# Rescheduling of the final layer norm around the late shared blocks, and of the mask conversion in the routing prologue

A Trainium2 kernel in raw Bass, reviewed for correctness before it was run.

## The reference

~~~python
import numpy as np
import jax
import jax.numpy as jnp
def _softmax(x, axis=-1):
    return jax.nn.softmax(x, axis=axis)
def _gelu(x):
    return jax.nn.gelu(x, approximate=True)
def _silu(x):
    return jax.nn.silu(x)
def _sigmoid(x):
    return jax.nn.sigmoid(x)
def _layernorm(x, axis=-1, eps=1e-05):
    m = jnp.mean(x, axis=axis, keepdims=True)
    v = jnp.var(x, axis=axis, keepdims=True)
    return (x - m) / jnp.sqrt(v + eps)
def _scatter_add(tgt, idx, src, axis=0):
    return tgt.at[idx].add(src)
def _segment_sum(src, seg, n):
    return jax.ops.segment_sum(src, seg, n)
kernel_name = 'mk_seq_postln_d1_jaxref_r4_80aa3b'
def setup_inputs(seed: int=0):
    np.random.seed(seed)
    _w = jnp.asarray
    def _L0_attn_setup():
        import jax, jax.numpy as jnp
        import numpy as np
        GROUP = 64
        MAX_REL = 32
        def _silu(x):
            return x * jax.nn.sigmoid(x)
        def _ln(x, w, b, eps=1e-05):
            m = x.mean(-1, keepdims=True)
            v = ((x - m) ** 2).mean(-1, keepdims=True)
            return (x - m) / jnp.sqrt(v + eps) * w + b
        def _rope(x):
            n, d = (x.shape[-2], x.shape[-1])
            half = d // 2
            pos = jnp.arange(n, dtype=x.dtype)
            inv_freq = 10000.0 ** (-jnp.arange(half, dtype=x.dtype) / half)
            sinusoid = pos[:, None] * inv_freq[None, :]
            sin, cos = (jnp.sin(sinusoid), jnp.cos(sinusoid))
            x1, x2 = (x[..., :half], x[..., half:])
            return jnp.concatenate([x1 * cos - x2 * sin, x2 * cos + x1 * sin], axis=-1)
        key = jax.random.key(seed)
        ks = jax.random.split(key, 8)
        B, N, D, QK, H = (4, 1024, 256, 64, 512)
        s = 0.02
        return {'x': jax.random.normal(ks[0], (B, N, D), dtype=jnp.float32), 'ln1_w': jnp.ones((D,), jnp.float32), 'ln1_b': jnp.zeros((D,), jnp.float32), 'Wqk': jax.random.normal(ks[1], (QK, D), jnp.float32) * s, 'bqk': jnp.zeros((QK,), jnp.float32), 'Wv': jax.random.normal(ks[2], (H, D), jnp.float32) * s, 'bv': jnp.zeros((H,), jnp.float32), 'Wg': jax.random.normal(ks[3], (H, D), jnp.float32) * s, 'bg': jnp.zeros((H,), jnp.float32), 'Wo': jax.random.normal(ks[4], (D, H), jnp.float32) * s, 'bo': jnp.zeros((D,), jnp.float32), 'ln2_w': jnp.ones((D,), jnp.float32), 'ln2_b': jnp.zeros((D,), jnp.float32), 'gamma': jax.random.normal(ks[5], (4, QK), jnp.float32) * 0.02, 'beta': jnp.zeros((4, QK), jnp.float32), 'pos_emb': jax.random.normal(ks[6], (2 * MAX_REL + 1,), jnp.float32)}
    _L0_attn_in = _L0_attn_setup()
    def _L0_ffn_setup():
        import jax, jax.numpy as jnp
        import numpy as np
        import math
        N_EMBD = 256
        HIDDEN = 4 * N_EMBD
        N_EXPERTS = 8
        TOP_K = 2
        B, T = (4, 512)
        def new_gelu(x):
            c = math.sqrt(2.0 / math.pi)
            return 0.5 * x * (1.0 + jnp.tanh(c * (x + 0.044715 * x * x * x)))
        def _moe_forward(x, Wfc_s, bfc_s, Wproj_s, bproj_s, Wr, Wfc, bfc, Wproj, bproj):
            Bb, Tt, C = x.shape
            xf = x.reshape(Bb * Tt, C)
            N = Bb * Tt
            shared = new_gelu(xf @ Wfc_s + bfc_s) @ Wproj_s + bproj_s
            logits = xf @ Wr
            probs = jax.nn.softmax(logits, axis=-1)
            topk_p, topk_i = jax.lax.top_k(probs, TOP_K)
            topk_p = topk_p / jnp.sum(topk_p, axis=-1, keepdims=True)
            gate = jnp.zeros((N, N_EXPERTS), dtype=xf.dtype)
            gate = gate.at[jnp.arange(N)[:, None], topk_i].add(topk_p)
            routed = jnp.zeros_like(xf)
            for e in range(N_EXPERTS):
                h = new_gelu(xf @ Wfc[e] + bfc[e]) @ Wproj[e] + bproj[e]
                routed = routed + h * gate[:, e:e + 1]
            return (shared + routed).reshape(Bb, Tt, C)
        key = jax.random.key(seed)
        ks = jax.random.split(key, 10)
        s = 0.02
        return {'x': jax.random.normal(ks[0], (B, T, N_EMBD), dtype=jnp.float32), 'Wfc_s': jax.random.normal(ks[1], (N_EMBD, HIDDEN), dtype=jnp.float32) * s, 'bfc_s': jnp.zeros((HIDDEN,), dtype=jnp.float32), 'Wproj_s': jax.random.normal(ks[2], (HIDDEN, N_EMBD), dtype=jnp.float32) * s, 'bproj_s': jnp.zeros((N_EMBD,), dtype=jnp.float32), 'Wr': jax.random.normal(ks[3], (N_EMBD, N_EXPERTS), dtype=jnp.float32) * s, 'Wfc': jax.random.normal(ks[4], (N_EXPERTS, N_EMBD, HIDDEN), dtype=jnp.float32) * s, 'bfc': jnp.zeros((N_EXPERTS, HIDDEN), dtype=jnp.float32), 'Wproj': jax.random.normal(ks[5], (N_EXPERTS, HIDDEN, N_EMBD), dtype=jnp.float32) * s, 'bproj': jnp.zeros((N_EXPERTS, N_EMBD), dtype=jnp.float32)}
    _L0_ffn_in = _L0_ffn_setup()
    _d = {'L0_attn_x': _L0_attn_in['x'], 'L0_attn_ln1_w': _L0_attn_in['ln1_w'], 'L0_attn_ln1_b': _L0_attn_in['ln1_b'], 'L0_attn_Wqk': _L0_attn_in['Wqk'], 'L0_attn_bqk': _L0_attn_in['bqk'], 'L0_attn_Wv': _L0_attn_in['Wv'], 'L0_attn_bv': _L0_attn_in['bv'], 'L0_attn_Wg': _L0_attn_in['Wg'], 'L0_attn_bg': _L0_attn_in['bg'], 'L0_attn_Wo': _L0_attn_in['Wo'], 'L0_attn_bo': _L0_attn_in['bo'], 'L0_attn_ln2_w': _L0_attn_in['ln2_w'], 'L0_attn_ln2_b': _L0_attn_in['ln2_b'], 'L0_attn_gamma': _L0_attn_in['gamma'], 'L0_attn_beta': _L0_attn_in['beta'], 'L0_attn_pos_emb': _L0_attn_in['pos_emb'], 'L0_ffn_Wfc_s': _L0_ffn_in['Wfc_s'], 'L0_ffn_bfc_s': _L0_ffn_in['bfc_s'], 'L0_ffn_Wproj_s': _L0_ffn_in['Wproj_s'], 'L0_ffn_bproj_s': _L0_ffn_in['bproj_s'], 'L0_ffn_Wr': _L0_ffn_in['Wr'], 'L0_ffn_Wfc': _L0_ffn_in['Wfc'], 'L0_ffn_bfc': _L0_ffn_in['bfc'], 'L0_ffn_Wproj': _L0_ffn_in['Wproj'], 'L0_ffn_bproj': _L0_ffn_in['bproj']}
    _x0 = _d['L0_attn_x']
    _d['L0_attn_x'] = jax.random.normal(jax.random.fold_in(jax.random.key(seed), 1), (8, 512, 256), dtype=_x0.dtype)
    del _x0
    return _d
def reference(L0_attn_x, L0_attn_ln1_w, L0_attn_ln1_b, L0_attn_Wqk, L0_attn_bqk, L0_attn_Wv, L0_attn_bv, L0_attn_Wg, L0_attn_bg, L0_attn_Wo, L0_attn_bo, L0_attn_ln2_w, L0_attn_ln2_b, L0_attn_gamma, L0_attn_beta, L0_attn_pos_emb, L0_ffn_Wfc_s, L0_ffn_bfc_s, L0_ffn_Wproj_s, L0_ffn_bproj_s, L0_ffn_Wr, L0_ffn_Wfc, L0_ffn_bfc, L0_ffn_Wproj, L0_ffn_bproj):
    def _L0_attn_ref(x, ln1_w, ln1_b, Wqk, bqk, Wv, bv, Wg, bg, Wo, bo, ln2_w, ln2_b, gamma, beta, pos_emb):
        import jax, jax.numpy as jnp
        import numpy as np
        GROUP = 64
        MAX_REL = 32
        def _silu(x):
            return x * jax.nn.sigmoid(x)
        def _ln(x, w, b, eps=1e-05):
            m = x.mean(-1, keepdims=True)
            v = ((x - m) ** 2).mean(-1, keepdims=True)
            return (x - m) / jnp.sqrt(v + eps) * w + b
        def _rope(x):
            n, d = (x.shape[-2], x.shape[-1])
            half = d // 2
            pos = jnp.arange(n, dtype=x.dtype)
            inv_freq = 10000.0 ** (-jnp.arange(half, dtype=x.dtype) / half)
            sinusoid = pos[:, None] * inv_freq[None, :]
            sin, cos = (jnp.sin(sinusoid), jnp.cos(sinusoid))
            x1, x2 = (x[..., :half], x[..., half:])
            return jnp.concatenate([x1 * cos - x2 * sin, x2 * cos + x1 * sin], axis=-1)
        b, n, d = x.shape
        G = GROUP
        x = _ln(x, ln1_w, ln1_b)
        qk = _silu(x @ Wqk.T + bqk)
        v = _silu(x @ Wv.T + bv)
        heads = qk[..., None, :] * gamma + beta
        quad_q, lin_q, quad_k, lin_k = (heads[..., i, :] for i in range(4))
        quad_q, lin_q, quad_k, lin_k = map(_rope, (quad_q, lin_q, quad_k, lin_k))
        g = n // G
        rs = lambda t: t.reshape(b, g, G, t.shape[-1])
        qq, lq, qkk, lk, vg = map(rs, (quad_q, lin_q, quad_k, lin_k, v))
        idx = jnp.arange(G)
        dist = jnp.clip(jnp.abs(idx[:, None] - idx[None, :]), 0, MAX_REL)
        bias = pos_emb[dist]
        quad_att = jnp.einsum('bgid,bgjd->bgij', qq, qkk) / G + bias
        attn = jax.nn.relu(quad_att) ** 2
        quad_out = jnp.einsum('bgij,bgje->bgie', attn, vg)
        lin_kv = jnp.einsum('bgnd,bgne->bde', lk, vg) / n
        lin_out = jnp.einsum('bgnd,bde->bgne', lq, lin_kv)
        qo = quad_out.reshape(b, n, -1)
        lo = lin_out.reshape(b, n, -1)
        gate = _silu(x @ Wg.T + bg)
        out = gate * (qo + lo)
        out = out @ Wo.T + bo
        return _ln(out, ln2_w, ln2_b)
    def _L0_ffn_ref(x, Wfc_s, bfc_s, Wproj_s, bproj_s, Wr, Wfc, bfc, Wproj, bproj):
        import jax, jax.numpy as jnp
        import numpy as np
        import math
        N_EMBD = 256
        HIDDEN = 4 * N_EMBD
        N_EXPERTS = 8
        TOP_K = 2
        B, T = (4, 512)
        def new_gelu(x):
            c = math.sqrt(2.0 / math.pi)
            return 0.5 * x * (1.0 + jnp.tanh(c * (x + 0.044715 * x * x * x)))
        def _moe_forward(x, Wfc_s, bfc_s, Wproj_s, bproj_s, Wr, Wfc, bfc, Wproj, bproj):
            Bb, Tt, C = x.shape
            xf = x.reshape(Bb * Tt, C)
            N = Bb * Tt
            shared = new_gelu(xf @ Wfc_s + bfc_s) @ Wproj_s + bproj_s
            logits = xf @ Wr
            probs = jax.nn.softmax(logits, axis=-1)
            topk_p, topk_i = jax.lax.top_k(probs, TOP_K)
            topk_p = topk_p / jnp.sum(topk_p, axis=-1, keepdims=True)
            gate = jnp.zeros((N, N_EXPERTS), dtype=xf.dtype)
            gate = gate.at[jnp.arange(N)[:, None], topk_i].add(topk_p)
            routed = jnp.zeros_like(xf)
            for e in range(N_EXPERTS):
                h = new_gelu(xf @ Wfc[e] + bfc[e]) @ Wproj[e] + bproj[e]
                routed = routed + h * gate[:, e:e + 1]
            return (shared + routed).reshape(Bb, Tt, C)
        return _moe_forward(x, Wfc_s, bfc_s, Wproj_s, bproj_s, Wr, Wfc, bfc, Wproj, bproj)
    x = L0_attn_x
    x = _layernorm(x + _L0_attn_ref(x, L0_attn_ln1_w, L0_attn_ln1_b, L0_attn_Wqk, L0_attn_bqk, L0_attn_Wv, L0_attn_bv, L0_attn_Wg, L0_attn_bg, L0_attn_Wo, L0_attn_bo, L0_attn_ln2_w, L0_attn_ln2_b, L0_attn_gamma, L0_attn_beta, L0_attn_pos_emb), axis=-1)
    x = _layernorm(x + _L0_ffn_ref(x, L0_ffn_Wfc_s, L0_ffn_bfc_s, L0_ffn_Wproj_s, L0_ffn_bproj_s, L0_ffn_Wr, L0_ffn_Wfc, L0_ffn_bfc, L0_ffn_Wproj, L0_ffn_bproj), axis=-1)
    return x
_drawn_inputs = setup_inputs
def setup_inputs(seed=0):
    import zlib
    import numpy as np
    out = dict(_drawn_inputs(seed))
    spreads = {'L0_attn_ln1_w': (1.0, 0.2),
     'L0_attn_ln1_b': (0.0, 0.1),
     'L0_attn_bqk': (0.0, 2.0),
     'L0_attn_bv': (0.0, 0.1),
     'L0_attn_bg': (0.0, 0.1),
     'L0_attn_bo': (0.0, 0.1),
     'L0_attn_ln2_w': (1.0, 0.2),
     'L0_attn_ln2_b': (0.0, 0.1),
     'L0_attn_beta': (0.0, 0.8),
     'L0_ffn_bfc_s': (0.0, 0.1),
     'L0_ffn_bproj_s': (0.0, 0.1),
     'L0_ffn_bfc': (0.0, 0.323),
     'L0_ffn_bproj': (0.0, 0.1)}
    factors = {'L0_attn_Wqk': 8.0, 'L0_attn_gamma': 8.0}
    for name, (base, spread) in spreads.items():
        noise = np.random.default_rng([zlib.crc32(name.encode()), seed]).standard_normal(out[name].shape)
        drawn = base * np.exp(spread * noise) if base else spread * noise
        out[name] = jnp.asarray(drawn.astype(out[name].dtype))
    for name, factor in factors.items():
        out[name] = (out[name] * factor).astype(out[name].dtype)
    return out
~~~

## The kernel before

This version passed the check below.

Parts that the change does not touch are left out, as marked.

~~~python
from contextlib import ExitStack
import numpy as np
import concourse.bass as bass
from concourse import mybir
F32 = mybir.dt.float32
F32R = mybir.dt.float32r
BF16 = mybir.dt.bfloat16
I32 = mybir.dt.int32
U32 = mybir.dt.uint32
ALU = mybir.AluOpType
ACT = mybir.ActivationFunctionType
AX = mybir.AxisListType.X
P = 128
B, T, D = 8, 512, 256
N = B * T
QK = 64
E = 512
G = 64
MAX_REL = 32
HID = 1024
NE = 8
KD = D // P
KE = E // P
KH = HID // P
TT = T // P
NT = N // P
S = 512
ST = S // P
HS = S // 2
HT = HS // P
SHARED = N // S
FIRST = SHARED - 2
UNITS = (2 * N - NE) // HS + NE
BIG = (UNITS - NE) // 2
SMALL = UNITS - 2 * BIG
ROUTED = BIG + SMALL
assert ROUTED % 2 == 0
SLOTS = UNITS * HS
ROW = D + 2
NOWHERE = float(4 * N)
EPS = 1e-5
RSQRT_SEED = float(0x5F3759DF)
BQK, GQ, GK, BQ, BK, L1W, L1B, BG = 0, 2, 4, 6, 8, 10, 12, 14
NVEC = 18
# ... lines 45 to 82 left out
def moments(nc, link, st, mean, var, tmp):
    part = lambda i: st[:, :, i]
    nc.vector.tensor_tensor(mean, part(1), part(4), ALU.add)
    nc.vector.tensor_tensor(tmp, part(1), part(4), ALU.subtract)
# ... lines 87 to 91 left out
def build(nc, a, out):
    ctx = ExitStack()
    def sem(name):
        return ctx.enter_context(nc.semaphore(name))
    XHL = nc.dram_tensor("x1_parts", (B, P, 2 * KD * T), F32, kind="Internal").ap()
    X1D = nc.dram_tensor("x1_rows", (N, D), F32, kind="Internal").ap()
    XS = nc.dram_tensor("slot_rows", (SLOTS, ROW), F32, kind="Internal").ap()
    YY = nc.dram_tensor("expert_results", (2 * N, D), F32, kind="Internal").ap()
    with ctx:
        keep = lambda n, s, t: ctx.enter_context(nc.sbuf_tensor("k_" + n, s, t))
# ... lines 102 to 106 left out
        SHW = 1 - FIRST % 2
# ... lines 108 to 116 left out
        bank = [ctx.enter_context(nc.psum_tensor(f"bank{i}", [P, 512], F32)) for i in range(8)]
# ... lines 118 to 121 left out
def attention(nc, a, shared):
# ... lines 123 to 128 left out
    with ExitStack() as ctx:
        sb = lambda n, s, t=F32: ctx.enter_context(nc.sbuf_tensor("s_" + n, s, t))
        sem = lambda n: ctx.enter_context(nc.semaphore(n))
        pair = lambda n, s: [sb(n + p, s, F32R) for p in "hl"]
        vec = sb("vec", [P, NVEC])
        rope = sb("rope", [P, 2, T])
# ... lines 135 to 196 left out
        EMPTYINGS = B - 2
        EMPTY_ROWS = SLOTS // P // EMPTYINGS
        assert EMPTY_ROWS * EMPTYINGS * P == SLOTS
        CONSTS = 7
# ... lines 201 to 303 left out
        def _(act):
            copy = lambda o, i: nc.scalar.activation(o, i, ACT.Copy)
            def weights_hi(n):
                act.wait_ge(ld_w[n], 16)
# ... lines 308 to 316 left out
            def expert_chunk(j):
# ... lines 318 to 322 left out
                copy(e_hh[j % 4], e_h[j % 2]).then_inc(hh_rd, 1)
            def beside(*chunks):
                for j in chunks:
                    expert_chunk(j)
            def step(b):
                main, ahead, o, last = stages(b)
                at = lambda n: is_int(b) and b == n
                def keys():
                    act.wait_ge(heads_rd, 2 * b + 2)
# ... lines 332 to 339 left out
                if at(B + 2):
                    beside(7)
                if not is_int(b) or b >= 3:
                    act.wait_ge(lg_mm, b - 2)
# ... lines 344 to 367 left out
                if at(B):
                    beside(0, 1)
                if last:
                    for k in range(KD):
# ... lines 372 to 382 left out
                if at(B):
                    beside(2)
                if at(B + 1):
                    beside(6)
                if last:
                    act.wait_ge(lt_mm, c + 1)
                    copy(lgT[0:NE, :], bank[7][0:NE, :]).then_inc(lt_ev, 1)
                if at(B):
                    beside(3, 4, 5)
            weights_hi(0)
            act.wait_ge(ld_v0, 32)
# ... lines 394 to 398 left out
        def _(dve):
# ... lines 400 to 407 left out
            def stats(tiles, k, wait=None):
                for t, ap in enumerate(tiles):
                    if wait:
                        wait(t)
# ... lines 412 to 422 left out
            def two_rows(dst, src, n, before=0):
# ... lines 424 to 427 left out
                stt(dst, row_h[:, 0:n].bitcast(F32), mask2[:, 0:1], row_t[:, 0:n], ALU.mult, ALU.add).then_inc(tab_rd, 1)
            def beside(*chunks):
                for j in chunks:
                    dve.wait_ge(hh_rd, j + 1)
                    tt(e_hl[j % 4], e_h[j % 2], e_hh[j % 4].bitcast(F32), ALU.subtract).then_inc(hl_rd, 1)
            def step(b):
                main, ahead, o, last = stages(b)
                at = lambda n: is_int(b) and b == n
                c = b - 2
                if last:
# ... lines 438 to 447 left out
                if at(B + 1):
                    beside(3)
                if ahead or last:
                    rstd(0 if ahead else TT, 2 * TT if last else TT)
                if at(B + 1):
                    beside(4)
                if last:
                    need(dve, x1_st, 16 * c)
# ... lines 456 to 458 left out
                if at(B + 1):
                    beside(5)
                if main:
                    for s in range(2):
# ... lines 463 to 471 left out
                if o:
                    yo = [bank[6 + t // 2][:, t % 2 * D:t % 2 * D + D] for t in range(TT)]
                    stats(yo, TT, lambda t: t % 2 or dve.wait_ge(o_mm, 2 * (b - 1) + t // 2 + 1))
                    rstd(TT, 2 * TT)
                    for t in range(TT):
# ... lines 477 to 515 left out
                elif last:
                    if at(B):
                        beside(0, 1)
                    x1_rest()
                    beside(*((2,) if at(B) else (6, 7)))
            dve.wait_ge(ld_x, 16)
            stats([x_in[:, t, :] for t in range(TT)], 0)
# ... lines 523 to 535 left out
            dve.wait_ge(ld_c1, 16)
            for k, c in enumerate((BQ, BK)):
                link(nc.vector.tensor_scalar(offs[:, k, :], rope[:, 0, :], vec[:, c:c + 1], None, ALU.mult))
                link(stt(offs[:, k, :], rope[:, 1, :], vec[:, c + 1:c + 2], offs[:, k, :], ALU.mult, ALU.add))
# ... lines 540 to 556 left out
        def _(pe):
# ... lines 558 to 578 left out
            def proj(j):
                pe.wait_ge(hl_rd, j + 1)
                for t in range(TT):
                    out = bank[2 + t // 2][:, t % 2 * D:t % 2 * D + D]
                    cols = slice(t * P, (t + 1) * P)
                    if j == 0:
                        mm(out, ones2[:, :], bpj[SHW][:, :], start=t % 2 == 0, stop=False, skip_group_check=True)
                    for p, (hs, w) in enumerate(((e_hh, 1), (e_hl, 0), (e_hh, 0))):
                        last_i = mm(out, hs[j % 4][:, cols], wpj1[w][:, j, :], start=False, stop=j == KH - 1 and p == 2,
                                    skip_group_check=True)
                last_i.then_inc(pj_mm, 1)
            def beside(*chunks):
                for j in chunks:
                    fc(j)
                    if j >= 2:
                        proj(j - 2)
            def step(b):
                main, ahead, o, last = stages(b)
                c = b - 2
                at = lambda n: is_int(b) and b == n
                if at(B + 2):
                    fc(KH - 1)
# ... lines 601 to 681 left out
                if at(B):
                    beside(0, 1)
                if last:
                    pe.wait_ge(x1_rd, c + 1)
# ... lines 686 to 704 left out
                if at(B):
                    beside(2)
                if at(B + 1):
                    beside(6)
                if last:
                    if at(2):
# ... lines 711 to 721 left out
                if at(B):
                    beside(3, 4, 5)
                if at(B + 2):
                    for j in (5, 6, 7):
# ... lines 726 to 731 left out
STEP_LINKS = 33
SMALL_LINKS = 3
BLOCK_LINKS = 11
def experts(nc, a, out, shared):
# ... lines 736 to 740 left out
    with ExitStack() as ctx:
        sb = lambda n, s, t=F32: ctx.enter_context(nc.sbuf_tensor("s_" + n, s, t))
        sem = lambda n: ctx.enter_context(nc.semaphore(n))
        SHW = shared["SHW"]
# ... lines 745 to 752 left out
        RING = 4
# ... lines 754 to 761 left out
        PAIRS = len(pairs)
# ... lines 763 to 765 left out
        cnt = sb("cnt", [P, 8, NT])
        small_t = sb("small", [P, max(NE * MOST, BIG * NE)])
        n_big, n_small, start_big, start_small = (sb(n, [P, NE]) for n in ("n_big", "n_small", "start_big", "start_small"))
        pos = [sb(f"pos{i}", [P, NT], I32) for i in range(2)]
        owner_f = sb("owner_f", [P, ROUTED])
        owner = sb("owner", [P, ROUTED], I32)
        cst = sb("cst", [P, a["route"].shape[1]])
        tri = sb("tri", [P, 2, P])
        trib = sb("trib", [P, 2, P], BF16)
        st = sb("mst", [P, 2 * TT, 6])
        m_now, r_now, var, tmp = (sb(n, [P, 2 * TT]) for n in ("m_now", "r_now", "mvar", "mtmp"))
        half = sb("mhalf", [P, 2 * TT], I32)
        mean, rs = sb("mmean", [P, NT]), sb("mrs", [P, NT])
        fcb, yb = [bank[i] for i in (0, 1, 4, 5)], [bank[2:4], bank[6:8]]
        ld_c, ld_rows, ld_rows0 = sem("route_consts_loaded"), sem("rows_loaded"), sem("first_rows_loaded")
        ld_acc = sem("acc_loaded")
        ld_w = [sem(f"expert_{n}_loaded") for n in ("fc", "pj")]
        ld_b, ld_xb, ld_y = [sem(f"expert_biases_loaded{i}") for i in range(2)], sem("slots_loaded"), [sem(f"results_loaded{i}") for i in range(PAIRS)]
        whi_rd = [sem(f"expert_{n}_hi_ready") for n in ("fc", "pj")]
        w_rd, bpj_rd = [sem(f"expert_{n}_split") for n in ("fc", "pj")], sem("expert_bias_split")
        t_mm, xh_rd, xl_rd = sem("slots_transposed"), sem("slots_hi_ready"), sem("slots_lo_ready")
        y_ev, y_out = sem("y_evacuated"), sem("results_scattered")
        cum_rd, tri_rd, st_rd = sem("counts_read"), sem("masks_ready"), sem("statistics_ready")
        meta_rd = sem("slots_meta_ready")
        acc_rd = sem("acc_ready")
        e_rd, both_rd, cum_mm, own_rd = sem("exp_ready"), sem("choices_ready"), sem("counts_product"), sem("owners_ready")
        d_rd, rows_rd = sem("logits_shifted"), sem("rows_ready")
        sent = [sem(f"rows_sent{i}") for i in range(2)]
        dve_own = sem("vector_own2")
        tot_rd, o_rd, o_out = sem("totals_ready"), sem("out_ready"), sem("out_stored")
        yy_rd, all_rd, last_rd = sem("pairs_summed"), sem("rows_summed"), sem("last_row_ready")
        block = ctx.enter_context(nc.Block())
        x1_view = X1D.rearrange("(t p) d -> p t d", p=P)
        xs_view = (XS[0:BIG * S, :].rearrange("(r t p) w -> r p t w", t=ST, p=P),
                   XS[BIG * S:, :].rearrange("(r t p) w -> r p t w", t=HT, p=P))
        yy_view = YY.rearrange("(k t p) d -> k p t d", k=2, p=P)
        out_view = out.rearrange("(b t p) d -> b p t d", b=B, p=P)
        PLAIN = [("fc", j) for j in range(KH)]
        FIRST_T = PLAIN[0:7] + [("T", 0), ("T", 1)] + PLAIN[7:8]
        LATE = range(FIRST + ROUTED, SHARED + ROUTED)
        WITH_T = PLAIN[0:3] + [("T", 0)] + PLAIN[3:5] + [("T", 1)] + PLAIN[5:8]
        def side(r):
            return (r + FIRST) % 2
        def uses(r, i):
            return (r - side(i)) * 16
        def buffer(n, i, r):
            return i if r is not None else side(ROUTED) if late(n) else SHW
        def late(n):
            return is_int(n) and n in LATE
        def pool_splits(r, small):
            return BIG < r <= ROUTED if is_int(r) else small
        PIECES = [("sum", (0, 1)), ("statistics", (0, 1)), ("rstd", (0, 1)), ("statistics", (2, 3)), ("rstd", (2, 3)),
                  ("statistics", (4, 5)), ("rstd", (4, 5)), ("sum", (6,)), ("statistics", (6,)), ("rstd", (6,)),
                  ("sum", (7,)), ("statistics", (7,)), ("rstd", (7,))]
        AFTER = [(-1, 1), (-1, 3), (-1, 4), (-1, 6), (-1, 7), (0, 1), (0, 3), (0, 4), (0, 5), (0, 6)]
        SUMS = {(LATE[-1] + n, j): piece for (n, j), piece in zip(AFTER, PIECES)}
        NORMS = {(LATE[-1] + n, j): b for b, (n, j) in enumerate([(-1, 6), (-1, 7), (0, 1), (0, 3), (0, 5), (0, 6)])}
        POOL_ADDS = (2, 3, 4, 5)
        def order(blocks_fn, engine):
            for n in range(1, FIRST - 1):
                blocks_fn(n, n % 2, PLAIN, 0)
            blocks_fn(FIRST - 1, (FIRST - 1) % 2, FIRST_T, 0, r_next=0)
            blocks_fn(FIRST, side(0), WITH_T, 2, r=0, r_next=1)
            blocks_fn(FIRST + 1, side(1), WITH_T, 0, r=1, r_next=2)
            for first, rounds, small in ((2, (BIG - 3) // 2, False), (BIG + 1, (SMALL - 3) // 2, True)):
                with engine.Fori(0, rounds) as m:
                    for i in range(2):
                        r = m * 2 + first + i
                        blocks_fn(r + FIRST, side(i), WITH_T, 2 * (1 - i), r=r, r_next=r + 1, small=small)
                for r in (first + 2 * rounds, first + 2 * rounds + 1):
                    blocks_fn(r + FIRST, side(r), WITH_T if r < ROUTED - 1 else PLAIN, 2 * (1 - r % 2), r=r, r_next=r + 1)
            for n in LATE:
                blocks_fn(n, n % 2, PLAIN, 0)
        @block.sync
        def _(sp):
            def parts(n, i):
                src = XHL[bass.ds(n, 1)].rearrange("b p (q n) -> (b p) q n", q=2)
                for q, dst in enumerate((xh, xl)):
                    sp.dma_start(dst[i][:, :, :].bitcast(F32).rearrange("p k n -> p (k n)"), src[:, q, :]).then_inc(ld_xT[i], 16)
            sp.dma_start(rows[:, 0:ST, 0:D], x1_view[:, 0:ST, :]).then_inc(ld_rows0, 16)
            sp.dma_start(cst[:, :], a["route"]).then_inc(ld_c, 16)
            sp.dma_start(tri[:, :, :], a["tri"]).then_inc(ld_c, 16)
            sp.dma_start(rows[:, ST:, 0:D], x1_view[:, ST:, :]).then_inc(ld_rows, 16)
            sp.dma_start(acc[:, FIRST * ST:, :], x1_view[:, FIRST * ST:, :]).then_inc(ld_acc, 16)
            for n in range(2, FIRST):
                sp.wait_ge(fc_mm, (n - 1) * KH)
                parts(n, n % 2)
            sp.wait_ge(own_rd, 1)
            def expert(r, i, small=False):
                e = sp.value_load(owner[0:1, bass.ds(r, 1)], min_val=0, max_val=NE - 1)
                w = a["wall"][bass.ds(e, 1)].rearrange("e p a n -> (e p) a n")
                for c in range(2):
                    need(sp, w_rd[c], r * 4)
                    sp.dma_start(wstage[:, c, :], w[:, c, :]).then_inc(ld_w[c], 16)
                    if c == 0:
                        if is_int(r) and r == 0:
                            for k in range(2):
                                sp.wait_ge(sent[k], 16 * NT)
                        need(sp, t_mm, r * 2)
                        need(sp, meta_rd, r)
                        nt = size(r, small)
                        src = xs_view[0][bass.ds(r, 1)] if nt == ST else xs_view[1][bass.ds(r - BIG, 1)]
                        sp.dma_start(xb[:, 0:nt, :], src.rearrange("r p t w -> (r p) t w")).then_inc(ld_xb, 16)
                sp.wait_ge(h_ev, (r + FIRST - 1) * KH)
                sp.dma_start(bfc[i][:, :], a["bfc"][bass.ds(e, 1)].rearrange("e p n -> (e p) n")).then_inc(ld_b[i], 16)
                sp.dma_start(bpj_raw[i][:, :], a["bproj"][bass.ds(e, 1)].rearrange("e p n -> (e p) n")).then_inc(ld_b[i], 16)
            expert(0, side(0))
            expert(1, side(1))
            for first, rounds, small in ((2, (BIG - 3) // 2, False), (BIG + 1, (SMALL - 3) // 2, True)):
                with sp.Fori(0, rounds) as m:
                    for i in range(2):
# ... lines 877 to 879 left out
            for c in range(2):
                sp.wait_ge(w_rd[c], ROUTED * 4)
                sp.dma_start(wstage[:, c, :], a["wall"][NE][:, c, :]).then_inc(ld_w[c], 16)
            sp.wait_ge(h_ev, LATE[0] * KH - KH)
            w = side(ROUTED)
            sp.dma_start(bfc[w][:, :], a["bfc"][NE]).then_inc(ld_b[w], 16)
            sp.dma_start(bpj_raw[w][:, :], a["bproj"][NE]).then_inc(ld_b[w], 16)
            for n in LATE:
                sp.wait_ge(fc_mm, (n - 1) * KH)
                parts(n - ROUTED, n % 2)
# ... lines 890 to 944 left out
        def _(act):
# ... lines 946 to 952 left out
            def tokens(n, i, plan, bank0, r=None, r_next=None, small=False):
                w = buffer(n, i, r)
                for k, (kind, j) in enumerate(plan):
                    b = fcb[(bank0 + k) % 4]
                    cols = slice(0, P * (ST if r is None else size(r, small)))
# ... lines 958 to 970 left out
                    nc.scalar.activation(hh[j % RING][:, cols], h[j % 2][:, cols], ACT.Copy).then_inc(hh_rd, 1)
                    if j == 2 and is_int(n) and n == LATE[0]:
                        y_results(ROUTED - 1, 1 - i)
                    if j == 2 and r is not None and not (is_int(r) and r == 0):
                        y_results(r - 1, 1 - i, small)
                    if is_int(n) and (n, j) in NORMS:
                        normed(NORMS[n, j])
            def normed(b):
                act.wait_ge(st_rd, [b in rows_ for kind, rows_ in PIECES if kind == "rstd"].index(True) + 1)
# ... lines 980 to 988 left out
            for b in range(B - 1):
                if b not in NORMS.values():
                    normed(b)
        @block.vector
        def _(dve):
            link = Links(dve, dve_own)
            tt, ts, stt, red = nc.vector.tensor_tensor, nc.vector.tensor_scalar, nc.vector.scalar_tensor_tensor, nc.vector.tensor_reduce
            per_expert = lambda ap: ap.rearrange("p (e t) -> p e t", e=1).to_broadcast([P, NE, NT])
            per_token = lambda ap: ap.rearrange("p (e t) -> p e t", t=1).to_broadcast([P, NE, NT])
            over_experts = lambda ap: ap.rearrange("p e t -> p t e")
            def shifted_logits():
                link(red(cnt[:, 0, :], logits[:, :, :], AX, ALU.max))
                tt(rt[0][:, :, :], logits[:, :, :].rearrange("p t e -> p e t"), per_expert(cnt[:, 0, :]), ALU.subtract).then_inc(d_rd, 1)
            def probabilities():
# ... lines 1003 to 1005 left out
                link(tt(rt[0][:, :, :], rt[1][:, :, :], per_expert(cnt[:, 1, :]), ALU.mult))
            def choose(k):
                link(red(cnt[:, 2 + k, :], over_experts(rt[0][:, :, :]), AX, ALU.max))
                link(tt(rt[2][:, :, :], rt[0][:, :, :], per_expert(cnt[:, 2 + k, :]), ALU.is_equal))
# ... lines 1010 to 1012 left out
                if k == 0:
                    link(stt(rt[0][:, :, :], choice[0][:, :, :], -2.0, rt[0][:, :, :], ALU.mult, ALU.add))
            def gates():
                tt(both[:, :], choice[0][:, :, :].rearrange("p e t -> p (e t)"), choice[1][:, :, :].rearrange("p e t -> p (e t)"),
                   ALU.add).then_inc(both_rd, 1)
# ... lines 1018 to 1021 left out
                link(last)
            def counts():
                dve.wait_ge(cum_mm, 1)
                c = yb[0][0]
# ... lines 1026 to 1030 left out
            def starts():
# ... lines 1032 to 1039 left out
                for n, first in ((n_big, start_big), (n_small, start_small)):
                    link(tt(over, n[:, :].rearrange("p (e k) -> p e k", e=1).to_broadcast([P, NE, NE]), before, ALU.mult))
                    link(red(first[:, :], over, AX, ALU.add))
                    if n is n_big:
# ... lines 1044 to 1047 left out
                        link(stt(n_small[:, :], n[:, :], -2.0, n_small[:, :], ALU.mult, ALU.add))
            def slots_in_blocks():
                link(tt(rt[2][:, :, :], rt[2][:, :, :], rt[1][:, :, :], ALU.subtract))
                link(tt(rt[2][:, :, :], rt[2][:, :, :], rt[3][:, :, :], ALU.add))
                link(stt(rt[1][:, :, :], per_token(n_big[:, :]), -float(S), rt[2][:, :, :], ALU.mult, ALU.add))
                link(ts(rt[3][:, :, :], rt[1][:, :, :], 0.0, None, ALU.is_ge))
                link(stt(rt[1][:, :, :], per_token(start_small[:, :]), float(HS), rt[1][:, :, :], ALU.mult, ALU.add))
                link(stt(rt[2][:, :, :], per_token(start_big[:, :]), float(S), rt[2][:, :, :], ALU.mult, ALU.add))
                link(ts(rt[1][:, :, :], rt[1][:, :, :], 1.0, float(BIG * S), ALU.mult, ALU.add))
                link(tt(rt[1][:, :, :], rt[1][:, :, :], rt[2][:, :, :], ALU.subtract))
                link(tt(rt[1][:, :, :], rt[1][:, :, :], rt[3][:, :, :], ALU.mult))
                link(tt(rt[2][:, :, :], rt[2][:, :, :], rt[1][:, :, :], ALU.add))
            def slots():
                for k in range(2):
                    link(tt(rt[k][:, :, :], choice[k][:, :, :], rt[2][:, :, :], ALU.mult))
                for k in range(2):
                    last = red(cnt[:, 6 + k, :], over_experts(rt[k][:, :, :]), AX, ALU.add)
                link(last)
                for k in range(2):
                    last = nc.vector.tensor_copy(pos[k][:, :], cnt[:, 6 + k, :])
                link(last)
            def owners():
                for k, (lo, n, first) in enumerate(((0, BIG, start_big), (BIG, SMALL, start_small))):
                    cmp = small_t[:, 0:n * NE].rearrange("p (r e) -> p r e", e=NE)
                    link(tt(cmp, cst[:, BLOCK:BLOCK + n].rearrange("p (r k) -> p r k", k=1).to_broadcast([P, n, NE]),
                            first[:, :].rearrange("p (r k) -> p r k", r=1).to_broadcast([P, n, NE]), ALU.is_ge))
                    link(red(owner_f[:, lo:lo + n], cmp, AX, ALU.add))
                ts(owner[:, :], owner_f[:, :], -1.0, None, ALU.add).then_inc(own_rd, 1)
            def split_piece(r, i, piece, small):
                c, q = piece // 4, piece % 4
                n = KD * HID // 4
                if q == 0:
                    dve.wait_ge(ld_w[c], r * 16 + 16)
                    dve.wait_ge((fc_mm, pj_mm)[c], (r + FIRST - 1) * KH)
                w = [p[:].rearrange("p k n -> p (k n)")[:, q * n:(q + 1) * n] for p in (wfc, wpj)[c][i]]
                src = wstage[:, c, q * n:(q + 1) * n]
                if pool_splits(r, small):
                    dve.wait_ge(whi_rd[c], (r - BIG - 1) * 4 + q + 1)
                else:
                    link(nc.vector.tensor_copy(w[0], src))
                tt(w[1], src, w[0].bitcast(F32), ALU.subtract).then_inc(w_rd[c], 1)
            def slots_meta(r, i, small):
                nt = size(r, small)
                if not late(r + FIRST):
                    dve.wait_ge(ld_xb, r * 16 + 16)
                    need(dve, y_out, tiles(r - 1, small) * 16)
                    nc.vector.tensor_copy(dest[i][:, 0:nt], xb[:, 0:nt, D])
                    nc.vector.tensor_copy(gate[i][:, 0:nt], xb[:, 0:nt, D + 1]).then_inc(meta_rd, 1)
                dve.wait_ge(ld_b[i], uses(r, i) + 32)
                link(nc.vector.tensor_copy(row_h[:, 0:D], bpj_raw[i][:, :]))
                link(tt(row_t[:, 0:D], bpj_raw[i][:, :], row_h[:, 0:D].bitcast(F32), ALU.subtract))
                link(ts(row_t[:, 0:D], row_t[:, 0:D], mask2[:, 1:2], None, ALU.mult))
                stt(bpj[i][:, :], row_h[:, 0:D].bitcast(F32), mask2[:, 0:1], row_t[:, 0:D], ALU.mult, ALU.add).then_inc(bpj_rd, 1)
            def masks():
                dve.wait_ge(ld_c, 32)
                nc.vector.tensor_copy(trib[:, :, :], tri[:, :, :]).then_inc(tri_rd, 1)
            beside = {(1, 0): lambda: choose(1), (1, 1): gates, (1, 4): counts, (1, 5): starts, (1, 6): slots_in_blocks,
                      (1, 7): slots, (2, 0): owners}
            def shared_result(n, i):
                dve.wait_ge(pj_mm, (n + 1) * KH)
                if late(n):
                    dve.wait_ge(ld_acc, 16)
                for t in range(ST):
                    tok = bass.ds((n - ROUTED if late(n) else n) * ST + t, 1)
                    x1 = acc[:, tok, :] if late(n) else rows[:, tok, 0:D]
                    tt(acc[:, tok, :].rearrange("p o d -> p (o d)"), yb[i][t // 2][:, t % 2 * D:t % 2 * D + D],
                       x1.rearrange("p o d -> p (o d)"), ALU.add).then_inc(acc_rd, 1)
            def total(piece, batch_rows):
                for b in batch_rows:
                    sums = pairs[b % PAIRS]
                    if piece == "sum":
                        dve.wait_ge(yy_rd, b + 1)
                        if b >= FIRST:
                            dve.wait_ge(acc_rd, b * TT + TT)
                        tt(sums[:, 0:TT * D], sums[:, 0:TT * D], acc[:, b * TT:(b + 1) * TT, :].rearrange("p t d -> p (t d)"),
                           ALU.add).then_inc(tot_rd, 1)
                    if piece == "statistics":
                        if b in POOL_ADDS:
                            dve.wait_ge(all_rd, POOL_ADDS.index(b) + 1)
                        else:
                            dve.wait_ge(tot_rd, b + 1 - sum(other < b for other in POOL_ADDS))
                        for t in range(TT):
                            last = nc.vector.bn_stats(st[:, b % 2 * TT + t, :], sums[:, t * D:(t + 1) * D])
                if piece == "statistics":
                    link(last)
                if piece == "rstd":
                    b, n = batch_rows[0], len(batch_rows) * TT
                    at, now = slice(b % 2 * TT, b % 2 * TT + n), slice(b * TT, b * TT + n)
                    moments(nc, link, st[:, at, :], m_now[:, at], var[:, at], tmp[:, at])
                    rsqrt(nc, link, r_now[:, at], half[:, at], var[:, at], tmp[:, at])
                    nc.vector.tensor_copy(rs[:, now], r_now[:, at])
                    stt(mean[:, now], m_now[:, at], -1.0, r_now[:, at], ALU.mult, ALU.mult).then_inc(st_rd, 1)
            def tokens(n, i, plan, bank0, r=None, r_next=None, small=False):
                for k, (kind, j) in enumerate(plan):
                    cols = slice(0, P * (ST if r is None else size(r, small)))
                    if kind == "T":
                        cols = slice(0, size(r_next, small) * P)
                        dve.wait_ge(xh_rd, r_next * 2 + j + 1)
                        tt(xl[1 - i][:, j, cols], fcb[(bank0 + k) % 4][:, cols], xh[1 - i][:, j, cols].bitcast(F32), ALU.subtract).then_inc(xl_rd, 1)
                        continue
                    dve.wait_ge(hh_rd, n * KH + j + 1)
                    tt(hl[j % RING][:, cols], h[j % 2][:, cols], hh[j % RING][:, cols].bitcast(F32), ALU.subtract).then_inc(hl_rd, 1)
                    if is_int(n) and (n, j) in beside:
                        beside[n, j]()
                    if j == 2 and (r is None or (is_int(r) and r == 0)) and not (is_int(n) and n in (0, LATE[0])):
                        if is_int(n) and n == 1:
                            dve.wait_ge(ld_rows0, 16)
                        if is_int(n) and n == 2:
                            dve.wait_ge(ld_rows, 16)
                        shared_result(n - 1, 1 - i)
                    if is_int(n) and (n, j) in SUMS:
                        total(*SUMS[n, j])
                    if r_next is not None:
                        split_piece(r_next, 1 - i, j, small)
                if r_next is not None:
                    slots_meta(r_next, 1 - i, small)
            def counted(n, *args, **kw):
                if is_int(n):
                    if link.loop:
                        link.end(loop_steps[0])
                    tokens(n, *args, **kw)
                else:
                    kw.setdefault("small", False)
                    first = 2 if kw.get("r") is None else FIRST + (BIG + 1 if kw["small"] else 2)
                    loop_steps[0] = SMALL - 3 if kw["small"] else BIG - 3
                    link.enter(n, first, 0 if kw.get("r") is None else SMALL_LINKS if kw["small"] else BLOCK_LINKS)
                    tokens(n, *args, **kw)
                    link.leave()
            loop_steps = [0]
            shifted_logits()
            masks()
            probabilities()
            choose(0)
            order(counted, dve)
            done = len(SUMS)
            for piece in PIECES[done:done + PIECES[done:].index(("sum", (B - 1,)))]:
                total(*piece)
            shared_result(LATE[-1], LATE[-1] % 2)
            for piece in PIECES[-3:]:
                total(*piece)
            dve.wait_ge(st_rd, [kind for kind, rows_ in PIECES].count("rstd"))
            for t in range((B - 1) * TT, B * TT):
                ts(acc[:, t, :], pairs[(B - 1) % PAIRS][:, t % TT * D:(t % TT + 1) * D], rs[:, t:t + 1], mean[:, t:t + 1],
                   ALU.mult, ALU.add).then_inc(last_rd, 1)
        @block.tensor
        def _(pe):
            mm = nc.tensor.matmul
            def project(n, i, j, r, small):
                w = buffer(n, i, r)
                pe.wait_ge(hl_rd, n * KH + j + 1)
                if j == 0:
                    if r is not None or late(n):
                        e = ROUTED if late(n) else r
                        pe.wait_ge(bpj_rd, e + 1)
                        pe.wait_ge(w_rd[1], (e + 1) * 4)
                    if late(n) and n < LATE[0] + 2:
                        pe.wait_ge(y_ev, tiles(n - FIRST - 1, False))
                    elif late(n):
                        pe.wait_ge(acc_rd, (n - 1 - ROUTED) * ST)
                    elif r is None or (is_int(r) and r < 2):
                        need(pe, acc_rd, (n - 1) * ST)
                    else:
                        pe.wait_ge(y_ev, tiles(r - 1, small))
                    if is_int(n) and n == 2:
                        pe.wait_ge(cum_rd, 1)
                for t in range(ST if r is None else size(r, small)):
                    o = yb[i][t // 2][:, t % 2 * D:t % 2 * D + D]
                    cols = slice(t * P, (t + 1) * P)
                    if j == 0:
                        mm(o, ones2[:, :], bpj[w][:, :], start=t % 2 == 0, stop=False, skip_group_check=True)
                    hs = (hh[j % RING], hl[j % RING], hh[j % RING])
                    for p, ws in enumerate((1, 0, 0)):
                        last = mm(o, hs[p][:, cols], wpj[w][ws][:, j, :], start=False,
                                  stop=j == KH - 1 and p == 2, skip_group_check=True)
                last.then_inc(pj_mm, 1)
            def tokens(n, i, plan, bank0, r=None, r_next=None, small=False):
                w = buffer(n, i, r)
                before = PLAIN if r is None else FIRST_T if is_int(r) and r == 0 else WITH_T
                for k, (kind, j) in enumerate(plan):
                    if k >= 4:
                        okind, oj = plan[k - 4]
                        if okind == "fc":
                            pe.wait_ge(h_ev, n * KH + oj + 1)
                        else:
                            pe.wait_ge(xl_rd, r_next * 2 + oj + 1)
# ... lines 1233 to 1256 left out
                    for c in range(KD):
                        for p, (ws, xs) in enumerate(((0, xl), (1, xh), (0, xh))):
                            last = mm(b[:, cols], wfc[w][ws][:, c, rows_], xs[i][:, c, cols], start=c == 0 and p == 0,
                                      stop=c == KD - 1 and p == 2)
# ... lines 1261 to 1270 left out
                    elif not (is_int(n) and n == 1):
                        if is_int(n) and n == LATE[0]:
                            project(n - 1, 1 - i, KH - 2 + j, ROUTED - 1, small)
                        elif r is None:
# ... lines 1275 to 1278 left out
            for j in (KH - 2, KH - 1):
                project(LATE[-1], LATE[-1] % 2, j, None, False)
KEY = 0
MOST = N // HS
FULL = KEY + NE
BEFORE = FULL + MOST
BLOCK = BEFORE + NE * NE
TOK = BLOCK + BIG
GO_ON = TOK + NT
# ... lines 1288 to 1305 left out
def layout(i):
    f = {k: np.asarray(v) for k, v in i.items()}
    A, F = "L0_attn_", "L0_ffn_"
    halves = lambda x: np.concatenate([x[..., QK // 2:], x[..., :QK // 2]], -1)
    twice = lambda x, y: np.stack([np.concatenate([x, y]), np.concatenate([halves(x), halves(y)])], 1)
    chunks = lambda x: x.reshape(-1, P, x.shape[-1]).transpose(1, 0, 2)
    g, be, bqk = f[A + "gamma"], f[A + "beta"], f[A + "bqk"]
    vec = np.concatenate([twice(bqk, bqk), twice(g[0], g[1]), twice(g[2], g[3]), twice(be[0], be[1]), twice(be[2], be[3]),
# ... lines 1314 to 1326 left out
    return {"x": f[A + "x"].reshape(N, D), "vec": vec, "wqk": wqk, "wv": chunks(f[A + "Wv"].T), "wg": chunks(f[A + "Wg"].T),
            "wo": chunks(f[A + "Wo"].T), "rows": rows, "ext": np.tile(ext, G),
            "ln2": np.repeat(np.stack([f[A + "ln2_w"], f[A + "ln2_b"]])[None], P, 0), "wr": chunks(f[F + "Wr"]),
            "wall": wall, "bfc": bfc, "bproj": bproj}
def kernel(**inputs):
# ... lines 1332 to 1335 left out
    aps = {k: nc.dram_tensor(k, v.shape, mybir.dt.from_np(v.dtype), kind="ExternalInput").ap() for k, v in arrays.items()}
    out = nc.dram_tensor("out", (N, D), F32, kind="ExternalOutput").ap()
# ... lines 1338 to 1341 left out
~~~

## The change

The change moves Vector and Scalar work out of stretches where those engines have other things to do. The sum, statistics and rstd pieces of the last layer norm no longer start in the first late shared block. Six of them now run inside the last block and the rest after it, and only two batches are normalised by the Scalar engine between chunks. The bf16 conversion of the triangular masks leaves the serial routing prologue and runs in block 1 just before `gates`, whose product is the first to need the masks.

~~~diff
--- before.py
+++ after.py
@@ -816,11 +816,11 @@
             return BIG < r <= ROUTED if is_int(r) else small
         PIECES = [("sum", (0, 1)), ("statistics", (0, 1)), ("rstd", (0, 1)), ("statistics", (2, 3)), ("rstd", (2, 3)),
                   ("statistics", (4, 5)), ("rstd", (4, 5)), ("sum", (6,)), ("statistics", (6,)), ("rstd", (6,)),
                   ("sum", (7,)), ("statistics", (7,)), ("rstd", (7,))]
-        AFTER = [(-1, 1), (-1, 3), (-1, 4), (-1, 6), (-1, 7), (0, 1), (0, 3), (0, 4), (0, 5), (0, 6)]
+        AFTER = [(0, 0), (0, 1), (0, 3), (0, 4), (0, 5), (0, 6)]
         SUMS = {(LATE[-1] + n, j): piece for (n, j), piece in zip(AFTER, PIECES)}
-        NORMS = {(LATE[-1] + n, j): b for b, (n, j) in enumerate([(-1, 6), (-1, 7), (0, 1), (0, 3), (0, 5), (0, 6)])}
+        NORMS = {(LATE[-1] + n, j): b for b, (n, j) in enumerate([(0, 5), (0, 6)])}
         POOL_ADDS = (2, 3, 4, 5)
         def order(blocks_fn, engine):
             for n in range(1, FIRST - 1):
                 blocks_fn(n, n % 2, PLAIN, 0)
@@ -1100,9 +1100,9 @@
                 stt(bpj[i][:, :], row_h[:, 0:D].bitcast(F32), mask2[:, 0:1], row_t[:, 0:D], ALU.mult, ALU.add).then_inc(bpj_rd, 1)
             def masks():
                 dve.wait_ge(ld_c, 32)
                 nc.vector.tensor_copy(trib[:, :, :], tri[:, :, :]).then_inc(tri_rd, 1)
-            beside = {(1, 0): lambda: choose(1), (1, 1): gates, (1, 4): counts, (1, 5): starts, (1, 6): slots_in_blocks,
+            beside = {(1, 0): lambda: choose(1), (1, 1): lambda: (masks(), gates()), (1, 4): counts, (1, 5): starts, (1, 6): slots_in_blocks,
                       (1, 7): slots, (2, 0): owners}
             def shared_result(n, i):
                 dve.wait_ge(pj_mm, (n + 1) * KH)
                 if late(n):
@@ -1174,9 +1174,8 @@
                     tokens(n, *args, **kw)
                     link.leave()
             loop_steps = [0]
             shifted_logits()
-            masks()
             probabilities()
             choose(0)
             order(counted, dve)
             done = len(SUMS)
~~~

## The check

The check is the build for the chip, then a run in the instruction-level simulator with its race detector on. The run must end, and the outputs must be finite and agree with the reference within bounds. The ways it can end:

A. it passes
B. a data race: two accesses to the same memory (SBUF, PSUM or DRAM) that nothing orders, a PSUM bank conflict among them
C. a semaphore race: a wait that different increments can meet, or an increment or clear that is not ordered with a wait and can change what the wait sees
D. deadlock or hang: instructions wait on each other for ever, whether the build finds the cycle, the simulator stops, or the run times out
E. NaN or inf turns up in an output or on the way
F. wrong values: finite, but they differ from the reference by more than the check allows
G. a read of memory that was never written or still holds another tile's data, or an access out of bounds
H. the build refuses the kernel: no space, an operand or instruction that the hardware rules do not allow, or a check of the builder such as low-precision accumulation
I. the chip stops the program with an error

## The review, before the run

**Constants.** FIRST = 6, BIG = 15, SMALL = 9, ROUTED = 24, so LATE is 30 and 31.

**Pieces.** `SUMS` now holds `PIECES[0:6]` at (31, 0), (31, 1), (31, 3), (31, 4), (31, 5) and (31, 6). After `order`, `done` = 6 and the index of `("sum", (7,))` in `PIECES[6:]` is 4. So rstd(4,5), sum(6), statistics(6) and rstd(6) run next, then `shared_result(31)`, then the last three pieces. All 13 run once, in the old order.

**Semaphores of the tail.**
- sum(6) waits for `acc_rd` 28. `shared_result` of 0 to 5 gives 24, and that of 30, at (31, 2), gives 28. Safe.
- statistics(6) waits for `tot_rd` 6 + 1 − 4 = 3, which sums 0, 1 and 6 supply. Safe.
- `normed(0)` and `normed(1)` wait for `st_rd` 1, raised by Vector at (31, 3). Scalar reaches them at (31, 5) and (31, 6), after the `hh` copies of those chunks. Vector needs nothing from beyond them to reach (31, 3). Batches 2 to 6 are normalised after Scalar's loop and need `st_rd` 2 to 4, all raised without Scalar going further.

**Reuse of `pairs`.** The definition and the Pool and SP code are not shown. The order of sums and of `normed` calls is unchanged, so a reload that waits for an earlier `normed` still finds it. Even with few pairs, Vector stalled at (31, 4) has already written `hl` 4, so Scalar can reach `normed(0)` and `normed(1)`. No cycle found.

**`st`, `m_now`, `var`.** Each statistics piece follows the previous rstd, whose `link` waits cover its reads of `st`, and `link(last)` closes it before `moments`. Safe.

**Link counts.** `masks` makes no link, and the moved pieces run after both Fori loops. `SMALL_LINKS` and `BLOCK_LINKS` stay right.

**`trib`.** Written at (1, 1) and released by `tri_rd`. The counting product also needs `both_rd`, which `gates` raises just afterwards, so a PE wait on both at that product is met before `counts` at (1, 4).

**`cst`: the place that deserves the least trust.** SP loads `cst` and `tri`, both counted on `ld_c`. The only Vector wait for that load in the visible code is `dve.wait_ge(ld_c, 32)` inside `masks`. It used to stand before `probabilities()` and `choose(0)`, so it ordered every later Vector read of `cst` as well as the copy of `tri`.

Now the prologue is `shifted_logits()`, `probabilities()`, `choose(0)`, and block 1 runs `choose(1)` at (1, 0). The wait first occurs at (1, 1).

`cst` begins with `KEY = 0`, NE columns wide, one value per expert. `choose` computes an `is_equal` against the maximum and must still make a one-hot `choice[k]`. Its three hidden lines fit a multiplication by those keys, a maximum and a comparison, with rows 4 and 5 of `cnt` free for it. No other routine shown has a use for per-expert keys. Of the other columns, FULL, BEFORE and BLOCK belong to `starts` and `owners`, which run after (1, 1).

If so, `choose(0)` reads `cst` with no semaphore between it and the DMA write. The path through `d_rd` and `e_rd` only meets Scalar, which has no visible reason to wait for `ld_c`. The DMA page of the Trainium skill says landed data is known only from the full completion count.

In time the small load may well land first: two Vector passes, an exp and several more Vector passes precede the read. The values could then be right, but the pair is still unordered and the race detector sees that. If the load is late, the read finds bytes that the load has not yet written.

**Remaining doubt.** A second `ld_c` wait may sit in the hidden lines of `choose` or `probabilities`. Three lines each leave little room for one.

Numerics are untouched.

A 14%, B 74%, C 1%, D 4%, E 2%, F 1%, G 3%, H 1%, I 0%.

Forecast: B.

## The result

The version failed with a data race.

~~~text
RaceCondition: Single-core race (core 0)
READ(s_cst) without proper synchronization with prior op WRITE(s_cst) that updates route_consts_loaded to 16, but this READ only waited on route_consts_loaded >= 0. The prior op is SDMA packets on HWDGE queue of SP (qSPDynamicHW) engines 0,1,2,3,4,5,6,7,8,9,10,11,12,13,14,15 (#78 on engine 0).
Prior Instruction I-2931 :  SP DMACopy out=[dt.float32@s_cst_set:[[391, 128], [1, 391]]] in=[dt.float32@route_set:[[391, 128], [1, 391]]] queue=qSPDynamicHW mode=Copy oob_is_err=True cce_op=AluOpType.bypass single_packet=False ant_dge_precooked=True  update:S[route_consts_loaded]+=16
Current Instruction I-5261 : DVE TensorTensor wait:S[vector_own2]>=6 out=[dt.float32@s_y_set+512:[[1024, 128], [1, 256]]] in=[dt.float32@s_y_set+512:[[1024, 128], [1, 256]], dt.float32@s_cst_set:[[391, 128], [1, 8], [0, 32]]] op=AluOpType.mult  update:S[vector_own2]++1
~~~

## The repair

A later version passed the same check. Against the failing version:

~~~diff
--- before.py
+++ after.py
@@ -771,18 +771,19 @@
         owner = sb("owner", [P, ROUTED], I32)
         cst = sb("cst", [P, a["route"].shape[1]])
         tri = sb("tri", [P, 2, P])
         trib = sb("trib", [P, 2, P], BF16)
         st = sb("mst", [P, 2 * TT, 6])
         m_now, r_now, var, tmp = (sb(n, [P, 2 * TT]) for n in ("m_now", "r_now", "mvar", "mtmp"))
         half = sb("mhalf", [P, 2 * TT], I32)
         mean, rs = sb("mmean", [P, NT]), sb("mrs", [P, NT])
         fcb, yb = [bank[i] for i in (0, 1, 4, 5)], [bank[2:4], bank[6:8]]
+        ld_tri = sem("masks_loaded")
         ld_c, ld_rows, ld_rows0 = sem("route_consts_loaded"), sem("rows_loaded"), sem("first_rows_loaded")
         ld_acc = sem("acc_loaded")
         ld_w = [sem(f"expert_{n}_loaded") for n in ("fc", "pj")]
         ld_b, ld_xb, ld_y = [sem(f"expert_biases_loaded{i}") for i in range(2)], sem("slots_loaded"), [sem(f"results_loaded{i}") for i in range(PAIRS)]
         whi_rd = [sem(f"expert_{n}_hi_ready") for n in ("fc", "pj")]
         w_rd, bpj_rd = [sem(f"expert_{n}_split") for n in ("fc", "pj")], sem("expert_bias_split")
         t_mm, xh_rd, xl_rd = sem("slots_transposed"), sem("slots_hi_ready"), sem("slots_lo_ready")
         y_ev, y_out = sem("y_evacuated"), sem("results_scattered")
         cum_rd, tri_rd, st_rd = sem("counts_read"), sem("masks_ready"), sem("statistics_ready")
@@ -836,21 +837,21 @@
                     blocks_fn(r + FIRST, side(r), WITH_T if r < ROUTED - 1 else PLAIN, 2 * (1 - r % 2), r=r, r_next=r + 1)
             for n in LATE:
                 blocks_fn(n, n % 2, PLAIN, 0)
         @block.sync
         def _(sp):
             def parts(n, i):
                 src = XHL[bass.ds(n, 1)].rearrange("b p (q n) -> (b p) q n", q=2)
                 for q, dst in enumerate((xh, xl)):
                     sp.dma_start(dst[i][:, :, :].bitcast(F32).rearrange("p k n -> p (k n)"), src[:, q, :]).then_inc(ld_xT[i], 16)
+            sp.dma_start(cst[:, :], a["route"]).then_inc(ld_c, 16)
+            sp.dma_start(tri[:, :, :], a["tri"]).then_inc(ld_tri, 16)
             sp.dma_start(rows[:, 0:ST, 0:D], x1_view[:, 0:ST, :]).then_inc(ld_rows0, 16)
-            sp.dma_start(cst[:, :], a["route"]).then_inc(ld_c, 16)
-            sp.dma_start(tri[:, :, :], a["tri"]).then_inc(ld_c, 16)
             sp.dma_start(rows[:, ST:, 0:D], x1_view[:, ST:, :]).then_inc(ld_rows, 16)
             sp.dma_start(acc[:, FIRST * ST:, :], x1_view[:, FIRST * ST:, :]).then_inc(ld_acc, 16)
             for n in range(2, FIRST):
                 sp.wait_ge(fc_mm, (n - 1) * KH)
                 parts(n, n % 2)
             sp.wait_ge(own_rd, 1)
             def expert(r, i, small=False):
                 e = sp.value_load(owner[0:1, bass.ds(r, 1)], min_val=0, max_val=NE - 1)
                 w = a["wall"][bass.ds(e, 1)].rearrange("e p a n -> (e p) a n")
@@ -1093,19 +1094,19 @@
                     need(dve, y_out, tiles(r - 1, small) * 16)
                     nc.vector.tensor_copy(dest[i][:, 0:nt], xb[:, 0:nt, D])
                     nc.vector.tensor_copy(gate[i][:, 0:nt], xb[:, 0:nt, D + 1]).then_inc(meta_rd, 1)
                 dve.wait_ge(ld_b[i], uses(r, i) + 32)
                 link(nc.vector.tensor_copy(row_h[:, 0:D], bpj_raw[i][:, :]))
                 link(tt(row_t[:, 0:D], bpj_raw[i][:, :], row_h[:, 0:D].bitcast(F32), ALU.subtract))
                 link(ts(row_t[:, 0:D], row_t[:, 0:D], mask2[:, 1:2], None, ALU.mult))
                 stt(bpj[i][:, :], row_h[:, 0:D].bitcast(F32), mask2[:, 0:1], row_t[:, 0:D], ALU.mult, ALU.add).then_inc(bpj_rd, 1)
             def masks():
-                dve.wait_ge(ld_c, 32)
+                dve.wait_ge(ld_tri, 16)
                 nc.vector.tensor_copy(trib[:, :, :], tri[:, :, :]).then_inc(tri_rd, 1)
             beside = {(1, 0): lambda: choose(1), (1, 1): lambda: (masks(), gates()), (1, 4): counts, (1, 5): starts, (1, 6): slots_in_blocks,
                       (1, 7): slots, (2, 0): owners}
             def shared_result(n, i):
                 dve.wait_ge(pj_mm, (n + 1) * KH)
                 if late(n):
                     dve.wait_ge(ld_acc, 16)
                 for t in range(ST):
                     tok = bass.ds((n - ROUTED if late(n) else n) * ST + t, 1)
@@ -1170,18 +1171,19 @@
                     kw.setdefault("small", False)
                     first = 2 if kw.get("r") is None else FIRST + (BIG + 1 if kw["small"] else 2)
                     loop_steps[0] = SMALL - 3 if kw["small"] else BIG - 3
                     link.enter(n, first, 0 if kw.get("r") is None else SMALL_LINKS if kw["small"] else BLOCK_LINKS)
                     tokens(n, *args, **kw)
                     link.leave()
             loop_steps = [0]
             shifted_logits()
             probabilities()
+            dve.wait_ge(ld_c, 16)
             choose(0)
             order(counted, dve)
             done = len(SUMS)
             for piece in PIECES[done:done + PIECES[done:].index(("sum", (B - 1,)))]:
                 total(*piece)
             shared_result(LATE[-1], LATE[-1] % 2)
             for piece in PIECES[-3:]:
                 total(*piece)
             dve.wait_ge(st_rd, [kind for kind, rows_ in PIECES].count("rstd"))
~~~

## Which parts matter

Each of these was run through the same check:

- only the part of the repair at lines 780 to 780 (from `ld_c, ld_rows, ld_rows0 = sem("route_consts_loaded"), sem("rows_loaded`) of the failing version: failed with a data race, as before
- only the part of the repair at lines 1179 to 1179 (from `choose(0)`) of the failing version: failed with a semaphore race ("SemaphoreRace: DVE (I-5258) waits for semaphore $168 route_consts_loaded >= 16, which can be met by SP (I-2931) (incremented it to 16) and also by SP (I-2932) (incremented it to 32): on hardware the wait may pass after either.")
- the repair without its part at lines 845 to 847 (from `sp.dma_start(rows[:, 0:ST, 0:D], x1_view[:, 0:ST, :]).then_inc(ld_rows`) of the failing version: failed with a semaphore race ("SemaphoreRace: DVE (I-5258) waits for semaphore $169 route_consts_loaded >= 16, which can be met by SP (I-2931) (incremented it to 16) and also by SP (I-2932) (incremented it to 32): on hardware the wait may pass after either.")
- the repair without its part at lines 1102 to 1102 (from `dve.wait_ge(ld_c, 32)`) of the failing version: deadlocked ("DeadlockException: Deadlock detected! / simulate(): machine quiescent with 12 timeline(s) still parked — deadlock: /   core 0 I-2939: parked on SemWait { wait: SyncWait { sync_type: semaphore, id: 102, ant_name: Some("fc_product"), wait_mode: sem_ge_imm, wait_value: Some(16), wait_reg: None }, receive_overhead_ns: 0 }")
- the repair without its part at lines 1179 to 1179 (from `choose(0)`) of the failing version: failed with a data race, as before

## Why

**The fault.** The change takes `masks()` out of the prologue and calls it at (1, 1). With it goes `dve.wait_ge(ld_c, 32)`, its first line, and that wait guarded more than the masks.

SP loads two constants on one semaphore:
- `sp.dma_start(cst[:, :], a["route"]).then_inc(ld_c, 16)`
- `sp.dma_start(tri[:, :, :], a["tri"]).then_inc(ld_c, 16)`

Before the change, Vector ran `shifted_logits()`, `masks()`, `probabilities()`, `choose(0)`. The wait for 32 therefore stood ahead of every later Vector read of `cst`. After it, Vector runs `shifted_logits()`, `probabilities()`, `choose(0)`, then `choose(1)` at (1, 0), and meets the wait only at (1, 1).

**The message.** The writer I-2931 is the load of `s_cst`. The reader I-5261 multiplies a [128, 256] region by `s_cst` with pattern `[1, 8], [0, 32]`: NE = 8 columns, each repeated NT = 32 times. That is a per-expert value spread over the tokens, starting at column `KEY = 0`. The output offset of 512 is 2 × 256, which fits `rt[2]`, though the definition of `rt` is left out.

The read waits only for `vector_own2` >= 6. If every `link` counts one, the visible links already give seven before the same line in `choose(1)`: one in `shifted_logits`, one in `probabilities`, two plus the `k == 0` link in `choose(0)`, and two in `choose(1)`. So the reader lies in `choose(0)`, on one of its lines left out. No `ld_c` wait precedes it, hence "only waited on route_consts_loaded >= 0". By code order `choose(1)` was unguarded too; the tool names only the first read.

**What the repair does.** Three places act together:
- `dve.wait_ge(ld_c, 16)` before `choose(0)` restores the order. The repair without it raced as before.
- `ld_tri` on the load of `tri` makes 16 on `ld_c` mean one thing. With the wait alone, or with the repair minus its DMA part, the tool reported a semaphore race, since either load could meet 16.
- `dve.wait_ge(ld_tri, 16)` in `masks` follows from the split. Without it Vector still asks `ld_c` for 32, while SP now adds 16 to it once and never again. In code order SP's `cst` load comes first, then its loop over `fc_mm`. Vector's wait comes at (1, 1). Vector stops there, so block 1 cannot finish. The parked wait shown, `fc_product` for 16, equals `(n - 1) * KH` at n = 3 in SP's loop, so it looks like a consequence. Vector's own parked line is not printed.

The declaration of `ld_tri` alone changes nothing. This is a cure: the wait now covers the one load it needs, and the whole of it.

**What is unrelated.** The repair leaves `AFTER`, `SUMS` and `NORMS` as changed and passes, so the rescheduled tail is not at fault. Issuing `cst` and `tri` ahead of the first `rows` load is in the same part as the `ld_tri` change, so no run separates it. Issue order alone does not supply the missing completion wait.

**A smaller repair, not run.** `dve.wait_ge(ld_c, 32)` before `choose(0)`, with one semaphore kept, would need both loads complete and leave no ambiguity. It would also wait for `tri` earlier than necessary.

**Not settled:** whether the values read would have been wrong in the simulator, because the detector stopped the run first.

## On a chip

It could do harm: if the load of `cst` has not landed when `choose(0)` multiplies by it, Vector uses stale SBUF bytes and the routing is chosen from wrong keys, with nothing to report it. The DMA page of the Trainium skill says only the full semaphore count shows that the data landed. How often the load would lose, with several Vector passes and an exponential before the read, is shown nowhere.

## The review in hindsight

The review was right in letter and cause. The deciding step was to ask what else the moved wait had been ordering: "it ordered every later Vector read of `cst` as well as the copy of `tri`". It then went looking for a reader between the old place of the wait and the new one.

The reader itself is on lines left out. The review inferred it from the per-expert columns at `KEY = 0` and the need to make the choice one-hot. The message confirms the multiplication: by eight `cst` columns, each broadcast over 32 tokens. It does not show the maximum and the comparison.

It also closed the tail of the kernel with counts of `acc_rd`, `tot_rd` and `st_rd`. The repaired version keeps that tail and passes. No real flaw stands out; the doubt it left about a second hidden wait was fair, given what was visible.

## What to carry to other kernels

When a routine that begins with a semaphore wait is moved later, list every read and write on that engine between the old place and the new one, and what that engine signals to others in between, because the wait may have been ordering buffers the routine itself never touches. If two DMA loads in flight together share a semaphore, a wait for the first 16 names neither load: either wait for the sum, or give each load its own semaphore. After splitting a semaphore, recount every wait on the old one, since a total that can no longer be reached hangs the kernel.
